# A change to a kernel

A Trainium2 kernel in raw Bass. Each change is traced through the code before it is run; then its result is given, and at the end why.

## The inputs

From the reference program:

~~~python
kernel_name = 'mk_recurrent_d2_jaxref_r8_56ee85'
~~~

The reference program's inputs, by name, type and shape:

~~~text
L0_attn_x: float32 [4, 1024, 128]
L0_attn_Wq: float32 [128, 128]
L0_attn_Wk: float32 [128, 128]
L0_attn_Wv: float32 [128, 128]
L0_attn_Wproj: float32 [128, 128]
L0_attn_lq1: float32 [8]
L0_attn_lk1: float32 [8]
L0_attn_lq2: float32 [8]
L0_attn_lk2: float32 [8]
L0_ffn_w_gate: float32 [352, 128]
L0_ffn_w_up: float32 [352, 128]
L0_ffn_w_down: float32 [128, 352]
L1_attn_Wq: float32 [128, 128]
L1_attn_Wk: float32 [128, 128]
L1_attn_Wv: float32 [128, 128]
L1_attn_Wo: float32 [128, 128]
L1_attn_norm_const: float32 [1, 16, 1, 1]
L1_ffn_wg: float32 [8, 128]
L1_ffn_w1: float32 [8, 256, 128]
L1_ffn_w3: float32 [8, 256, 128]
L1_ffn_w2: float32 [8, 128, 256]
~~~

## The kernel

This version passes the check below. Parts that the changes do not touch are left out, as marked.

~~~python
import math
from contextlib import ExitStack, contextmanager
import numpy as np
import concourse.bass as bass
from concourse import mybir
F32 = mybir.dt.float32
F16 = mybir.dt.float16
U32 = mybir.dt.uint32
ALU = mybir.AluOpType
ACT = mybir.ActivationFunctionType
AX = mybir.AxisListType
ds = bass.ds
P = 128
BATCH, T, C = 4, 1024, 128
# ... lines 15 to 32 left out
SETS, SET = 2, BATCH // 2
SLOTS = (SET * 2 * T + EXPERTS * (P - 1)) // P
ROW = C + 1
# ... lines 36 to 54 left out
def once(eng, sem, count):
    if not (isinstance(count, int) and count <= 0):
        eng.wait_ge(sem, count)
@contextmanager
def phase(nc, label):
    sems = []
    with ExitStack() as ctx:
        def sb(name, cols, dt=F32):
            return ctx.enter_context(nc.sbuf_tensor(f"{label}_{name}", [P, cols], dt))[:, :]
        def bank(name, banks=1, dt=F32):
            return ctx.enter_context(nc.psum_tensor(f"{label}_{name}", [P, banks * (512 if dt == F32 else 1024)], dt))[:, :]
        def sem(name):
            sems.append(nc.alloc_semaphore(name=f"{label}_{name}"))
# ... lines 68 to 71 left out
def load_x(eng, io, m, b, start=0, end=KB):
    src = io["L0_attn_x"].rearrange("b (t p) c -> b p t c", p=P)[b]
    dst = m.x[:, b * T:(b + 1) * T].rearrange("p (t c) -> p t c", c=C)
    return eng.dma_start(dst[:, start:end], src[:, start:end])
def project_phase(nc, io, m):
    with phase(nc, "project") as (sb, bank, sem), ExitStack() as ctx:
# ... lines 78 to 103 left out
        for gu in range(2):
            jobs.append([(fp4_ratio[0:r, (3 * gu + i) * P:(3 * gu + i + 1) * P], r, P) for i, (_, r) in enumerate(ICH)])
# ... lines 106 to 119 left out
        qk_psum = qkv4[:, :, 0:2 * C].rearrange("p t (h d) -> p t h d", d=HD)
        part = [[x.rearrange("p (h s d) -> p h s d", s=4, d=HD) for x in pair] for pair in parts]
# ... lines 122 to 127 left out
        def run(eng, body, after=lambda u: None):
# ... lines 129 to 141 left out
        def _(dve):
            def body(a, b, c, d):
# ... lines 144 to 150 left out
                if a:
                    g, odd = a
                    once(dve, normed, g)
# ... lines 154 to 166 left out
                if c:
                    g, odd = c
                    dve.wait_ge(turned, g + 1)
                    once(dve, k_low, g)
# ... lines 171 to 177 left out
                if a:
# ... lines 179 to 182 left out
                    once(dve, xn_saved[odd], (g - odd) * 8)
                    once(dve, x_turned, g - 1)
# ... lines 185 to 215 left out
            def keep_weights(j):
# ... lines 217 to 219 left out
                else:
                    for i, (_, r) in enumerate(ICH):
                        ins = nc.vector.tensor_copy(m.down_w[0:r, i * P:(i + 1) * P], ps_w[0:r, i * P:(i + 1) * P])
                ins.then_inc(w_kept, 1)
            def after(u):
                if u == -2:
                    centre_values()
                    dve.wait_ge(ident_made, 1)
                    nc.vector.tensor_copy(m.ident16, m.ident).then_inc(ident_made, 1)
# ... lines 229 to 243 left out
        def _(sp):
# ... lines 245 to 264 left out
        def _(pool):
# ... lines 266 to 274 left out
            nc.gpsimd.memset(m.ident, 0.0).then_inc(const_made, 1)
            nc.gpsimd.memset(m.block_mask, 1.0).then_inc(const_made, 1)
            pool.wait_ge(const_made, 2)
            nc.gpsimd.affine_select(out=m.ident, in_=m.ident, compare_op=ALU.not_equal, fill=1.0, base=0,
# ... lines 279 to 287 left out
        def _(act):
# ... lines 289 to 294 left out
            def body(a, b, c, d):
# ... lines 296 to 300 left out
                if b:
                    g, odd = b
                    for h in range(2):
                        act.wait_ge(qkv_made[h], g + 1)
                        tiles = slice(h * GT // 2, (h + 1) * GT // 2)
                        nc.scalar.activation(sq.rearrange("p (t c) -> p t c", t=GT)[:, tiles], qkv4[:, tiles, 0:2 * C],
                                             ACT.Square).then_inc(squared, 1)
                        dst = m.v[:, ds((g - odd) * (T // 2), T)].rearrange("p (w t d) -> p t w d", w=PAIRS, d=C // PAIRS)
                        nc.scalar.activation(dst[:, odd * GT + h * GT // 2:odd * GT + (h + 1) * GT // 2],
                                             qkv4[:, tiles, 2 * C:3 * C].rearrange("p t (w d) -> p t w d", d=C // PAIRS),
# ... lines 311 to 338 left out
        def _(pe):
            def turn_quads(group, quads):
                g, odd = group
                for q in quads:
                    if q >= 2:
                        pe.wait_ge(qk_kept[q - 2], g + 1)
                    else:
                        once(pe, qk_kept[q + 2], g)
# ... lines 347 to 351 left out
            def body(a, b, c, d):
                if b:
# ... lines 354 to 357 left out
                    for h in range(2):
                        once(pe, half_normed[h], g)
                        once(pe, v_kept[h], g)
                        for j in range(h * GT // 2, (h + 1) * GT // 2):
                            ins = nc.tensor.matmul(qkv4[:, j, 0:3 * C], xn_t[odd][:, j * P:(j + 1) * P],
                                                   m.att_w[:, 0:3 * C], start=True, stop=True)
# ... lines 364 to 371 left out
                if a:
                    g, odd = a
                    pe.wait_ge(normed, g + 1)
                    once(pe, xt_kept, g)
                    for j in range(GT):
                        ins = nc.tensor.transpose(ps_xt[:, j * P:(j + 1) * P], xn[odd][:, j * P:(j + 1) * P], m.ident)
# ... lines 378 to 380 left out
            def after(u):
# ... lines 382 to 385 left out
                once(pe, w_kept, j)
                at = 0
                for src, rows, cols in jobs[j]:
                    ins = nc.tensor.transpose(ps_w[0:cols, at:at + rows], src, m.ident[0:rows, 0:rows])
# ... lines 390 to 431 left out
def attention_phase(nc, io, m):
    with phase(nc, "attend") as (sb, bank, sem), ExitStack() as ctx:
# ... lines 434 to 463 left out
        s_made, exp_made = ([[sem(f"{n}{k}_{p}") for p in range(2)] for k in range(NU)] for n in ("s_made", "exp_made"))
# ... lines 465 to 505 left out
        def _(sp):
# ... lines 507 to 520 left out
        def _(pool):
# ... lines 522 to 529 left out
            def mask(it, k):
                slot, u = divmod(k, NU)
                for pair in range(2):
                    pool.wait_ge(exp_made[u][pair], 2 * it + slot + 1)
                    pool.sem_inc(mask_go, 1)
                    for _, _, at, _ in UNITS[u][1]:
# ... lines 536 to 539 left out
            def square_heads(it):
                once(pool, head_var_made, it)
# ... lines 542 to 544 left out
            def quad(it, slot, last=False, heads_of=None):
                for u, (qc, segs) in enumerate(UNITS):
                    k = slot * NU + u
                    if u == 3 and not last:
                        once(pool, pv_made[NU - 1], 2 * it + slot)
# ... lines 550 to 573 left out
        def _(act):
            def exp(it, k, pair):
# ... lines 576 to 579 left out
                else:
                    once(act, pv_made[NU + u - PROBS // 2], 2 * it + slot)
# ... lines 582 to 602 left out
        def _(dve):
# ... lines 604 to 619 left out
            def place(it, n):
# ... lines 621 to 626 left out
                if n == 1:
                    dve.wait_ge(x_turned, it + 1)
                    once(dve, up_made, 4 * it)
# ... lines 630 to 679 left out
        def _(pe):
            def wait_free(it, *use):
# ... lines 682 to 688 left out
                elif user[0] == "gate":
                    once(pe, h_made, 4 * it + user[1] + 1)
                else:
                    once(pe, exp_made[user[1] % NU][user[2]], 2 * it + user[1] // NU + 1)
            def turn_x(it):
# ... lines 694 to 699 left out
                for i in range(GT):
                    ins = nc.tensor.transpose(dst[:, i * P:(i + 1) * P], xq[:, i * P:(i + 1) * P], m.ident)
# ... lines 702 to 715 left out
            def values(it, k):
# ... lines 717 to 720 left out
                if segs[0][0] == 0:
                    if qc >= 1:
                        pe.wait_ge(o_kept[qc - 1], 2 * it + slot + 1)
                    else:
                        once(pe, o_kept[NQC - 1], 2 * it + slot)
# ... lines 726 to 743 left out
            def turn_hidden(it, i):
                pe.wait_ge(hq_made, 4 * it + i + 1)
                once(pe, g_made, 4 * it + i)
                for c, (s, r) in enumerate(ICH):
                    ins = nc.tensor.transpose(ps_f[0:r, c * P:(c + 1) * P], hq[:, s:s + r], m.ident)
# ... lines 749 to 782 left out
def scatter_rows(pool, m, rows, scattered):
    for t, c in rows:
        g, j = divmod(t, SET * T // P)
        pool.indirect_dma_start(m.slots, bass.IndirectOffsetOnAxis(m.slot_index[g][c][:, j:j + 1], 0),
                                m.rows[c][:, t * ROW:(t + 1) * ROW], None).then_inc(scattered, 16)
def linear_phase(nc, io, m):
    with phase(nc, "linear") as (sb, bank, sem), ExitStack() as ctx:
        TB = T // P
        HT = 2
        PARTS = TB // HT
# ... lines 793 to 801 left out
        qk_sq = sb("qk_square", HT * 2 * C)
        qk = sb("qk1", TB * 2 * C)
# ... lines 804 to 806 left out
        LG, SG, TS = TB * EXPERTS, SET * TB * EXPERTS, SET * TB
# ... lines 808 to 811 left out
        before, earlier = sb("tokens_before", P), sb("experts_before", EXPERTS * EXPERTS)
# ... lines 813 to 819 left out
        after = sb("next_expert", BODIES, U32)
        slot1, slot2 = sb("slot1", TS), sb("slot2", TS)
        ps_f, ps_b, ps_c = bank("ps_f", 2), bank("ps_b", 2), bank("ps_c", 4)
# ... lines 823 to 835 left out
        qkv_made, qk_squared, v_kept, nsum_made, nroot_made, nrec_made, qk_normed = (
            [sem(f"{n}{i}") for i in range(PARTS)] for n in (
                "qkv_made", "qk_squared", "v_kept", "nsum_made", "nroot_made", "nrec_made", "qk_normed"))
        kv_made, kv_masked, kvo_made, kvo_kept = (sem(n) for n in ("kv_made", "kv_masked", "kvo_made", "kvo_kept"))
        q_turned, qt_kept, s_made, s_kept = (sem(n) for n in ("q_turned", "qt_kept", "s_made", "s_kept"))
# ... lines 841 to 844 left out
        c4 = ps_c.rearrange("p (t c) -> p t c", c=512)
        qk_tile = qk.rearrange("p (t c) -> p t c", c=2 * C)
        batch = lambda x, u: x[:, u * T:(u + 1) * T]
        of_set = lambda x, u: x[:, u % SET * LG:(u % SET + 1) * LG]
        row = lambda c, t: m.rows[c][:, t * ROW:(t + 1) * ROW]
        token = lambda t: m.rows[0][:, t * ROW:t * ROW + C]
# ... lines 851 to 853 left out
        def bank_pair(part):
            return c4[:, (part % 2) * HT:(part % 2 + 1) * HT]
# ... lines 856 to 863 left out
        def _(sp):
# ... lines 865 to 868 left out
            for u in range(BATCH):
                for h in range(2):
                    sp.wait_ge(normed[h], u + 1)
                once(sp, row_copied, 16 * u)
                sp.dma_start(rows[1][:, u * TB:(u + 1) * TB, 0:C],
                             rows[0][:, u * TB:(u + 1) * TB, 0:C]).then_inc(row_copied, 16)
# ... lines 875 to 881 left out
        def _(dve):
# ... lines 883 to 886 left out
            def turn_heads(u):
                dve.wait_ge(head_normed, u + 1)
                once(dve, proj_made, u)
# ... lines 890 to 904 left out
            def norm_terms(u):
                dve.wait_ge(sdev_made, u + 1)
                once(dve, normed[1], u)
# ... lines 908 to 935 left out
            def norm_qk(u, part):
# ... lines 937 to 939 left out
                if part == 0:
                    once(dve, q_turned, u)
                dve.wait_ge(v_kept[part], u + 1)
                dst = qk_tile[:, part * HT:(part + 1) * HT].rearrange("p t (h d) -> p t h d", d=HD)
                nc.vector.scalar_tensor_tensor(out=dst, in0=bcast(nrec.rearrange("p (t h) -> p t h", t=HT), 3, HD), scalar=1e12,
                                               in1=bank_pair(part)[:, :, 0:2 * C].rearrange("p t (h d) -> p t h d", d=HD),
                                               op0=ALU.min, op1=ALU.mult).then_inc(qk_normed[part], 1)
            def mask_kv(u):
                dve.wait_ge(kv_made, u + 1)
                nc.vector.tensor_tensor(kv, ps_b[:, 0:P], m.block_mask, ALU.mult).then_inc(kv_masked, 1)
            def place_pairs(g):
                dve.wait_ge(rank_made, g + 1)
                then(nc.vector.tensor_scalar(n_tiles, ps_b[:, 512 + SG:512 + SG + EXPERTS], P / 2 - 0.5, 1.0 / P, ALU.add, ALU.mult), g, 12)
# ... lines 953 to 957 left out
                then(nc.vector.scalar_tensor_tensor(out=grid(place), in0=bcast(first, 1, TS), scalar=float(P),
                                                    in1=grid(ps_b[:, 512:512 + SG]), op0=ALU.mult, op1=ALU.add), g, 16)
# ... lines 960 to 1005 left out
            def turn(u, heads=True, tokens=True, result=True):
# ... lines 1007 to 1027 left out
                if u % SET == SET - 1:
                    place_pairs(u // SET)
# ... lines 1030 to 1034 left out
        def _(pool):
# ... lines 1036 to 1038 left out
            def scatter(n, end):
                pool.wait_ge(row_copied, 16 * SET)
# ... lines 1041 to 1043 left out
            for c in range(2):
                nc.gpsimd.iota(m.rows[c].bitcast(U32).rearrange("p (t c) -> p t c", c=ROW)[:, :, C], pattern=[[2 * P, TILES]],
# ... lines 1046 to 1060 left out
            def turn(u, heads=True, tokens=True, result=True):
                if tokens:
                    add_x(u + 1)
                if heads:
                    normalise_heads(u + 2)
                if u == SET - 1:
                    scatter(0, NOW)
                if u == SET:
                    scatter(NOW, 2 * TS)
            normalise_heads(1)
            add_x(0)
            pool.wait_ge(row_marked, 2)
            run(pool, turn)
            pool.wait_ge(row_copied, 16 * BATCH)
            pool.wait_ge(index_made, SETS)
            pool.sem_inc(scatter_go, 1)
            scatter_rows(pool, m, [(t, c) for t in range(TS, TS + SOON) for c in range(2)], soon_scattered)
            pool.wait_ge(scattered, 16 * 2 * TS)
            pool.wait_ge(soon_scattered, 16 * 2 * SOON)
        @block.scalar
        def _(act):
            def dev(u):
                act.wait_ge(mom_made, u + 1)
                nc.scalar.activation(sdev, moments.rearrange("p (t k) -> p t k", k=2)[:, :, 1], ACT.Sqrt,
                                     bias=m.eps_ln[:, 0:1]).then_inc(sdev_made, 1)
            def norm(u):
                act.wait_ge(shift_made, u + 1)
                for h in range(2):
                    for j in half(h):
                        ins = nc.scalar.activation(token(u * TB + j), m.x[:, u * T + j * P:u * T + (j + 1) * P], ACT.Identity,
                                                   bias=shift[:, j:j + 1], scale=rstd[:, j:j + 1])
                    ins.then_inc(normed[h], 1)
            def keep_x(u, h):
                cols = slice(h * T // 2, (h + 1) * T // 2)
                act.wait_ge(x_turned[h], u + 1)
                nc.scalar.activation(xt[:, cols], ps_f[:, cols], ACT.Copy).then_inc(xt_kept[h], 1)
            def square_qk(u, part):
                act.wait_ge(qkv_made[part], u + 1)
                if part >= 1:
                    act.wait_ge(nsum_made[part - 1], u + 1)
                else:
                    once(act, nsum_made[PARTS - 1], u)
                nc.scalar.activation(qk_sq.rearrange("p (t c) -> p t c", t=HT), bank_pair(part)[:, :, 0:2 * C],
                                     ACT.Square).then_inc(qk_squared[part], 1)
                nc.scalar.activation(v[:, part * HT * P:(part + 1) * HT * P].rearrange("p (t c) -> p t c", t=HT),
                                     bank_pair(part)[:, :, 2 * C:3 * C], ACT.Copy).then_inc(v_kept[part], 1)
            def root_qk(u, part):
                act.wait_ge(nsum_made[part], u + 1)
                nc.scalar.activation(nroot, nsum, ACT.Sqrt).then_inc(nroot_made[part], 1)
            def keep_kvo(u):
                act.wait_ge(kvo_made, u + 1)
                nc.scalar.activation(kvo, ps_b[:, P:2 * P], ACT.Copy).then_inc(kvo_kept, 1)
            def keep_q(u):
                act.wait_ge(q_turned, u + 1)
                nc.scalar.activation(q_t, ps_b, ACT.Copy).then_inc(qt_kept, 1)
            def keep_s(u):
                act.wait_ge(s_made, u + 1)
                nc.scalar.activation(batch(m.s1, u), ps_b, ACT.Copy).then_inc(s_kept, 1)
            nc.scalar.activation(hdev, m.head_var, ACT.Sqrt, bias=m.eps_head[:, 0:1],
                                 scale=1.0 / (2 * HD * (1.0 - LAMBDA_INIT) ** 2)).then_inc(hdev_made, 1)
            dev(0), norm(0), keep_x(0, 0), keep_x(0, 1), square_qk(0, 0), root_qk(0, 0)
            def turn(u, heads=True, tokens=True, result=True):
                square_qk(u, 1)
                root_qk(u, 1)
                if result:
                    keep_s(u - 1)
                square_qk(u, 2)
                root_qk(u, 2)
                if tokens:
                    dev(u + 1)
                square_qk(u, 3)
                if tokens:
                    norm(u + 1)
                    keep_x(u + 1, 0)
                root_qk(u, 3)
                if tokens:
                    keep_x(u + 1, 1)
                    square_qk(u + 1, 0)
                keep_kvo(u)
                if tokens:
                    root_qk(u + 1, 0)
                keep_q(u)
            run(act, turn)
# ... lines 1144 to 1149 stand in the diff
                for j in range(TB):
                    ins = nc.tensor.matmul(ps_f[:, j * P:(j + 1) * P], y_t[:, j * P:(j + 1) * P], m.att_w[:, 3 * P:4 * P],
                                           start=True, stop=True)
# ... lines 1153 to 1158 stand in the diff
                    ins.then_inc(x_turned[h], 1)
            def route_logits(u):
# ... lines 1161 to 1172 stand in the diff
                    once(pe, qk_normed[PARTS + part - 2], u)
                for j in range(HT):
                    tile = part * HT + j
                    ins = nc.tensor.matmul(bank_pair(part)[:, j, 0:3 * C], xt[:, tile * P:(tile + 1) * P], m.att_w[:, 4 * P:7 * P],
                                           start=True, stop=True)
                ins.then_inc(qkv_made[part], 1)
            def count_ranks(g):
                pe.wait_ge(hot_made, SET * (g + 1))
                pe.wait_ge(s_kept, SET * (g + 1) - 1)
                rank = ps_b[:, 512:512 + SG + EXPERTS]
                nc.tensor.matmul(rank, before16, hot, start=True, stop=False)
                for j in range(1, TS + 1):
                    ins = nc.tensor.matmul(rank[:, j * EXPERTS:SG + EXPERTS], ones16, hot[:, 0:SG + EXPERTS - j * EXPERTS],
# ... lines 1186 to 1208 stand in the diff
                pe.wait_ge(qt_kept, u + 1)
# ... lines 1210 to 1217 stand in the diff
                if tokens:
                    project(u + 1)
                project_qkv(u, 1)
# ... lines 1221 to 1234 stand in the diff
                multiply_kvo(u)
                turn_q(u)
            run(pe, turn)
            attend(BATCH - 1)
def expert_phase(nc, io, out, m):
    with phase(nc, "expert") as (sb, bank, sem), ExitStack() as ctx:
        SB = BODY
        TT = 4
        HANDS = SET * T // P // TT
        READY = -(-SLOTS // SB) + 1
        EARLY = 5
        gap_exp, w_1, w_2 = sb("gap_exp", TILES), sb("weight1", TILES), sb("weight2", TILES)
        x_in = m.x_pairs
        x_t = [sb(f"x_t{i}", P) for i in range(3)]
        th, silu = [sb(f"tanh{i}", EI) for i in range(3)], [sb(f"silu{i}", EI) for i in range(3)]
        act_e, act_t = [sb(f"hidden{i}", EI) for i in range(3)], [sb(f"hidden_t{i}", EI) for i in range(2)]
        y_out = [sb(f"y_out{i}", TRIO * P) for i in range(2)]
        goal, spare = sb("goal", SETS * SLOTS, U32), sb("spare_row", BODY, U32)
        goal_now = [sb(f"goal_now{i}", TRIO, U32) for i in range(2)]
        y_in = [sb(f"y_in{k}", 2 * TT * P) for k in range(HANDS)]
        y_sum, ty, res = ([sb(f"{n}{k}", TT * P) for k in range(HANDS)] for n in ("y_sum", "y_tanh", "result"))
        ps_h = [bank(f"ps_h{i}") for i in range(3)]
        ps_x, ps_a = ([bank(f"{n}{i}") for i in range(2)] for n in ("ps_x", "ps_a"))
        ps_y = bank("ps_y")
        weigh, rows_scattered, spare_made = sem("weigh"), sem("rows_scattered"), sem("spare_made")
        x_loaded = [sem(f"x_loaded{i}") for i in range(2)]
        x_turned, xt_kept, h_made, th_made, silu_made, a_made, a_turned, at_kept, y_made, y_kept = (
            [sem(f"{n}{i}") for i in range(SB)] for n in (
                "x_turned", "xt_kept", "h_made", "th_made", "silu_made", "a_made", "a_turned", "at_kept", "y_made", "y_kept"))
        goal_kept, goal_set, y_sent = ([sem(f"{n}{i}") for i in range(2)] for n in ("goal_kept", "goal_set", "y_sent"))
        y_loaded, weighed1, weighed2, summed, ty_made, gated, scaled, res_made, stored = (
            [sem(f"{n}{k}") for k in range(HANDS)] for n in (
                "y_loaded", "weighed1_", "weighed2_", "summed", "ty_made", "gated", "scaled", "res_made", "stored"))
        send_go = sem("send_go")
        y_v = m.outputs[SPARE:SPARE + 2 * BATCH * T].rearrange("(n p) c -> p n c", p=P)
        out_v = out.rearrange("b (t p) c -> p (b t) c", p=P)
        by_tile = lambda x: x.rearrange("p (t c) -> p t c", c=C)
        x_tile = lambda s: x_in[s // TRIO][:, s % TRIO * ROW:s % TRIO * ROW + C]
        choice = lambda k, w: y_in[k].rearrange("p (t w c) -> p t w c", w=2, c=C)[:, :, w]
        FIRST_SENT = (-(-SLOTS // TRIO) + 1) // 2, -(-SLOTS // TRIO) // 2
        def first_tile(k, n):
            return TT * n if k == 0 else TT * (HANDS + k)
        def tiles_of(x, k, n):
            return x[:, ds(first_tile(k, n), TT)]
        def run(eng, pairs, rest):
            pairs(0, first=True)
            with eng.Fori(1, READY) as b:
                pairs(b)
            with eng.Fori(READY, READY + HANDS) as b:
                pairs(b, tok=b - READY)
            for b in range(READY + HANDS, BODIES):
                pairs(b, last=b == BODIES - 1)
            rest(BODIES - 1)
        last_hands = [(k, HANDS if k == 0 else 0) for k in range(HANDS)]
        block = ctx.enter_context(nc.Block())
        @block.sync
        def _(sp):
            def load_next(b, wait_rows=False):
                for i in range(2):
                    sp.wait_ge(x_turned[TRIO * i + TRIO - 1], b + 1)
                    sp.wait_ge(goal_kept[i], b + 1)
                    if wait_rows and i == SLOTS // TRIO % 2:
                        sp.wait_ge(rows_scattered, 16 * 2 * (SET * T // P - SOON))
                    load_tiles(sp, m, b + 1, i).then_inc(x_loaded[i], 16)
            def load_y(k, n):
                once(sp, summed[k], n)
                sp.dma_start(by_tile(y_in[k]), y_v[:, ds(2 * first_tile(k, n), 2 * TT)]).then_inc(y_loaded[k], 16)
            def store(k, n):
                sp.wait_ge(res_made[k], n + 1)
                sp.dma_start(out_v[:, ds(first_tile(k, n), TT)], by_tile(res[k])).then_inc(stored[k], 16)
            SECOND = SLOTS // SB
            load_next(0)
            with sp.Fori(1, SECOND - 1) as b:
                load_next(b)
            load_next(SECOND - 1, wait_rows=True)
            for b in range(SECOND, READY):
                load_next(b)
            for i in range(2):
                sp.wait_ge(y_sent[i], 16 * TRIO * FIRST_SENT[i])
            load_y(0, 0)
# ... lines 1315 to 1337 left out
        def _(pool):
            def send(b, i):
                pool.wait_ge(goal_kept[i], b + 1)
                once(pool, y_sent[i], 16 * TRIO * b)
# ... lines 1342 to 1349 left out
            def weigh_first(k, n):
                pool.wait_ge(weigh, 4)
                pool.wait_ge(y_loaded[k], 16 * n + 16)
                nc.gpsimd.tensor_tensor(choice(k, 0), choice(k, 0), bcast(tiles_of(w_1, k, n), 2, C), ALU.mult).then_inc(weighed1[k], 1)
# ... lines 1354 to 1357 left out
            later = [(t, c) for t in range(SET * T // P + SOON, TILES) for c in range(2)]
# ... lines 1359 to 1379 left out
        def _(dve):
# ... lines 1381 to 1387 left out
            def keep_goal(b, i):
                once(dve, x_loaded[i], 16 * b)
                nc.vector.tensor_tensor(goal[:, ds(BODY * b + TRIO * i, TRIO)],
                                        x_in[i].bitcast(U32).rearrange("p (j c) -> p j c", c=ROW)[:, :, C],
                                        spare[:, TRIO * i:TRIO * (i + 1)], ALU.max).then_inc(goal_kept[i], 1)
            def keep_y(b, s):
                dve.wait_ge(y_made[s], b + 1)
                if s % TRIO == 0:
                    once(dve, y_sent[s // TRIO], 16 * TRIO * b)
                nc.vector.tensor_copy(y_out[s // TRIO][:, s % TRIO * P:(s % TRIO + 1) * P], ps_y[:, 0:P]).then_inc(y_kept[s], 1)
            def weigh_second(k, n):
                dve.wait_ge(y_loaded[k], 16 * n + 16)
                nc.vector.tensor_tensor(choice(k, 1), choice(k, 1), bcast(tiles_of(w_2, k, n), 2, C), ALU.mult).then_inc(weighed2[k], 1)
# ... lines 1401 to 1404 left out
            def finish(k, n):
# ... lines 1406 to 1409 left out
                once(dve, stored[k], 16 * n)
# ... lines 1411 to 1446 left out
        def _(act):
# ... lines 1448 to 1489 left out
        def _(pe):
            def turn_x(b, s):
                if s % TRIO == 0:
                    once(pe, x_loaded[s // TRIO], 16 * b)
                if s >= 2:
                    pe.wait_ge(xt_kept[s - 2], b + 1)
                else:
                    once(pe, xt_kept[SB + s - 2], b)
                nc.tensor.transpose(ps_x[s % 2][:, 0:P], x_tile(s), m.ident).then_inc(x_turned[s], 1)
            def up(b, s, expert):
# ... lines 1500 to 1502 left out
                else:
                    once(pe, a_made[SB + s - 3], b)
                nc.tensor.matmul(ps_h[s % 3], x_t[s % 3], m.w13[:, ds(expert * (2 * EI), 2 * EI)], start=True,
                                 stop=True).then_inc(h_made[s], 1)
            def turn_a(b, s):
# ... lines 1508 to 1510 left out
                else:
                    once(pe, at_kept[SB + s - 2], b)
                for c in range(2):
                    ins = nc.tensor.transpose(ps_a[s % 2][:, c * P:(c + 1) * P], act_e[s % 3][:, c * P:(c + 1) * P], m.ident)
                ins.then_inc(a_turned[s], 1)
            def down(b, s, expert):
# ... lines 1517 to 1519 left out
                else:
                    once(pe, y_kept[SB - 1], b)
# ... lines 1522 to 1561 left out
def build(nc, io, out):
    with ExitStack() as ctx:
# ... lines 1564 to 1567 left out
        m.outputs = nc.dram_tensor("expert_outputs", (SPARE + 2 * BATCH * T, C), F32, kind="Internal").ap()
# ... lines 1569 to 1571 left out
        m.ident, m.block_mask = sb("ident", P), sb("block_mask", P)
# ... lines 1573 to 1586 left out
        m.slot_index = [[sb(f"slot_index{g}_{c}", SET * T // P, U32) for c in range(2)] for g in range(SETS)]
# ... lines 1588 to 1600 left out
def laid_out(given):
    subs = [given[n].reshape(PAIRS, QUADS, 2, HD, C).transpose(0, 2, 1, 3, 4).reshape(C, C).T
            for n in ("L0_attn_Wq", "L0_attn_Wk")]
    proj = given["L0_attn_Wproj"].T.reshape(PAIRS, QUADS, 2 * HD, C).transpose(1, 0, 2, 3).reshape(C, C)
    att = [*subs, given["L0_attn_Wv"].T, proj, *(given[n].T for n in ("L1_attn_Wq", "L1_attn_Wk", "L1_attn_Wv", "L1_attn_Wo"))]
    up = np.concatenate([given["L1_ffn_w1"], given["L1_ffn_w3"]], axis=1)
    down = given["L1_ffn_w2"].reshape(EXPERTS, C, EI // P, P)
    return {"att_w_laid": np.concatenate(att, axis=1), "w13_laid": up.transpose(2, 0, 1).reshape(C, EXPERTS * 2 * EI),
            "w2_laid": down.transpose(3, 0, 2, 1).reshape(P, EXPERTS * EI), "wg_laid": given["L1_ffn_wg"].T}
def kernel(**inputs):
# ... lines 1611 to 1623 left out
    out = nc.dram_tensor("out", (BATCH, T, C), F32, kind="ExternalOutput").ap()
    build(nc, io, out)
    return run_bass_kernel_spmd(nc, [arrays], core_ids=[0]).results[0]["out"]
~~~

## The check

Each version is built for the chip and then run in the instruction-level simulator with its race detector on. The run must end, and the outputs must be finite and agree with the reference within bounds. A version can fail by a data race, a semaphore race, a deadlock, NaN or inf, wrong values, a read of memory that it has not written, or a refusal by the build. The simulator fills memory that was never written with NaN and refuses most reads of bytes that still belong to an earlier tile. The race detector takes semaphore waits and drains, with what follows from them, as order. Queue order serves between TensorE's matmuls and transposes, except in the row-tile case below; on another engine it does not order a compute instruction's write after an earlier compute instruction's read, whatever the distance. It also counts as data races, when nothing orders them, two engines on one PSUM bank and 32-partition quadrant, reads included; two matmuls from different row tiles of one tiling mode into one bank and quadrant; and two Pool instructions in which different Q7 cores both read or both write the same 16 partitions, the cores being counted from each operand's start partition. A wait on an engine's compute instruction covers its earlier compute instructions. Most reads of SBUF or PSUM bytes last written under another tensor's name are refused, padding included.

## Change 1, to the kernel above

~~~diff
--- before.py
+++ after.py
@@ -1144,6 +1144,9 @@
             keep_s(BATCH - 1)
         @block.tensor
         def _(pe):
+            def stay_awake(n):
+                for _ in range(n):
+                    nc.tensor.matmul(ps_b[:, 512:512 + P], m.ident, m.ident, start=True, stop=True)
             def project(u):
                 pe.wait_ge(y_turned, u + 1)
                 once(pe, route[0], u)
@@ -1153,6 +1156,7 @@
                 ins.then_inc(proj_made, 1)
             def turn_x(u):
                 for h in range(2):
+                    stay_awake(5 if h == 0 else 1)
                     pe.wait_ge(normed[h], u + 1)
                     for j in half(h):
                         ins = nc.tensor.transpose(ps_f[:, j * P:(j + 1) * P], token(u * TB + j), m.ident)
@@ -1161,12 +1165,16 @@
                 if u == 0:
                     pe.wait_ge(wg_loaded, 16)
                 for h in range(2):
+                    stay_awake(1)
                     pe.wait_ge(xt_kept[h], u + 1)
                     for j in half(h):
                         ins = nc.tensor.matmul(ps_f[:, j * EXPERTS:(j + 1) * EXPERTS], xt[:, j * P:(j + 1) * P], m.wg,
                                                start=True, stop=True)
                 ins.then_inc(logits_made, 1)
             def project_qkv(u, part):
+                if part == PARTS - 1:
+                    once(pe, s_kept, u)
+                    stay_awake(3)
                 if part >= 2:
                     pe.wait_ge(qk_normed[part - 2], u + 1)
                 else:
@@ -1186,23 +1194,27 @@
                                            start=False, stop=j == TS)
                 ins.then_inc(rank_made, 1)
             def multiply_kv(u, part):
+                if part == PARTS - 2:
+                    stay_awake(4)
                 pe.wait_ge(qk_normed[part], u + 1)
                 pe.wait_ge(v_kept[part], u + 1)
-                if part == 0:
-                    once(pe, s_kept, u)
                 for j in range(part * HT, (part + 1) * HT):
                     ins = nc.tensor.matmul(ps_b[:, 0:P], v[:, j * P:(j + 1) * P], qk_tile[:, j, C:2 * C],
                                            start=j == 0, stop=j == TB - 1)
                 if part == PARTS - 1:
                     ins.then_inc(kv_made, 1)
             def turn_q(u):
-                pe.wait_ge(kvo_kept, u + 1)
                 if u % SET == SET - 1:
                     pe.wait_ge(route[16], u // SET + 1)
+                else:
+                    stay_awake(2)
+                pe.wait_ge(kvo_kept, u + 1)
                 for j in range(TB):
                     ins = nc.tensor.transpose(ps_b[:, j * P:(j + 1) * P], qk_tile[:, j, 0:C], m.ident)
                 ins.then_inc(q_turned, 1)
             def multiply_kvo(u):
+                if u % SET < SET - 1:
+                    stay_awake(2)
                 pe.wait_ge(kv_masked, u + 1)
                 nc.tensor.matmul(ps_b[:, P:2 * P], kv, m.att_w[:, 7 * P:8 * P], start=True, stop=True).then_inc(kvo_made, 1)
             def attend(u):
@@ -1210,8 +1222,10 @@
                 for j in range(TB):
                     ins = nc.tensor.matmul(ps_b[:, j * P:(j + 1) * P], q_t[:, j * P:(j + 1) * P], kvo, start=True, stop=True)
                 ins.then_inc(s_made, 1)
+            stay_awake(10)
             pe.wait_ge(const_made, 6)
             project(0)
+            stay_awake(15)
             turn_x(0)
             route_logits(0), project_qkv(0, 0)
             def turn(u, heads=True, tokens=True, result=True):
@@ -1221,14 +1235,14 @@
                 if result:
                     attend(u - 1)
                 project_qkv(u, 2)
-                if u % SET == SET - 1:
-                    count_ranks(u // SET)
                 project_qkv(u, 3)
                 for part in range(PARTS - 1):
                     multiply_kv(u, part)
                 if tokens:
                     turn_x(u + 1)
                     route_logits(u + 1)
+                if u % SET == SET - 1:
+                    count_ranks(u // SET)
                 multiply_kv(u, PARTS - 1)
                 if tokens:
                     project_qkv(u + 1, 0)
~~~

### Trace

1. The diff, hunk by hunk.
- Hunk 1: new `stay_awake(n)`, n matmuls `m.ident` × `m.ident` into `ps_b[:, 512:512 + P]` (second bank of `ps_b`, columns 512..639), `start=True, stop=True`, no semaphore.
- Hunk 2: `stay_awake(5 or 1)` in `turn_x`, before the wait on `normed[h]`.
- Hunk 3: `stay_awake(1)` in `route_logits` before `xt_kept[h]`; in `project_qkv` part 3, `once(pe, s_kept, u)` and `stay_awake(3)`.
- Hunk 4: `stay_awake(4)` in `multiply_kv` part 2; the `s_kept` wait leaves part 0; `turn_q` moves `kvo_kept` below the `route[16]` wait and gains `stay_awake(2)` on even u; `multiply_kvo` gains `stay_awake(2)` on even u.
- Hunk 5: `stay_awake(10)` before `const_made`, `stay_awake(15)` after `project(0)`.
- Hunk 6: `count_ranks` moves to just before `multiply_kv(u, PARTS - 1)`.

2. Constants. TB = 8, HT = 2, PARTS = 4, SET = 2, TS = 16. `ps_b` is [128, 1024] fp32: bank A is columns 0..511, bank B is 512..1023. EXPERTS is left out; `rank` lies in bank B from column 512.

3. Legality of the new matmul. Both operands are `m.ident`, an F32 [128, 128] SBUF tile written in `project_phase` by `memset` and `affine_select`; the output is 128 fp32 columns inside one bank. The operands are legal. The phase exit that orders `m.ident` for this phase (lines 68 to 71) is left out; the transposes in `turn_x` read the same tile.

4. Users of bank B. TensorE: `count_ranks`, `turn_q` (j = 4..7), `attend` (j = 4..7), `stay_awake`. ScalarE: `keep_q` and `keep_s`, which copy all of `ps_b`. VectorE: `place_pairs`, steps 12 and 16. Bank A alone: `multiply_kv`, `multiply_kvo`, `mask_kv`, `keep_kvo`. The Trainium skill, "PSUM — Partial Sum Buffer", states that two engines on one bank and quadrant collide even at disjoint columns, so each dummy must be ordered against those three readers.

5. Prologue. `stay_awake(10)`, `stay_awake(15)` and the dummies in `turn_x(0)` and `route_logits(0)` precede `turn_q(0)`. The first reader of bank B is `keep_q(0)`, behind `q_turned >= 1`, which `turn_q(0)` raises later on the TensorE queue. No reader is open in the prologue.

6. Turn u = 0 (`run` is left out; `result` is taken as false here since `attend(-1)` has no meaning). `once(pe, s_kept, 0)` emits nothing. Dummies in `project_qkv(0, 3)`, `multiply_kv(0, 2)`, `turn_x(1)`, `route_logits(1)`, `multiply_kvo(0)`, `turn_q(0)` all come before the transposes of `turn_q(0)`. Does the dummy in `turn_q`, ahead of `kvo_kept`, meet `keep_kvo`? That reads `ps_b[:, P:2 * P]`, bank A; the dummy writes bank B. Likewise `mask_kv` reads `ps_b[:, 0:P]`. Different banks.

7. Turn u = 1. Is `keep_q(0)` finished before the next dummy? `project(2)` and `project_qkv(1, 1)` hold no dummy. `attend(0)` waits `qt_kept >= 1`, then overwrites both banks and raises `s_made` to 1. `keep_s(0)` reads both banks. The next dummy is in `project_qkv(1, 3)`, behind `once(pe, s_kept, 1)`, which `keep_s(0)` meets. That line closes it, and also covers `multiply_kv(1, 0)`, which lost its own wait but follows on the same queue.

8. Can the earlier `s_kept` wait block? On ScalarE, `keep_s(u - 1)` follows `square_qk(u, 1)` and `root_qk(u, 1)`, which need `qkv_made[1]`, issued before `attend(u - 1)`. In the old code `count_ranks` waited `s_kept >= 1` at this place for u = 1, and `root_qk(u, 1)` depends on VectorE work for part 1, which `project_qkv(u, 3)` needs anyway through `qk_normed[1]`. No cycle forms.

9. Rank data, g = 0. New order in turn 1: `turn_x(2)`, `route_logits(2)` with dummies, then `count_ranks(0)`, `multiply_kv(1, 3)`, `project_qkv(2, 0)`, `multiply_kvo(1)`, `turn_q(1)`. After `count_ranks`: `multiply_kv` part 3 has no dummy (only part 2); `project_qkv` part 0 has none; `multiply_kvo(1)` has none since 1 % 2 < 1 is false; `turn_q(1)` takes the `route[16] >= 1` wait before any write. So `place_pairs(0)` reads unspoilt ranks, and step 16, the later of its two printed PSUM reads, is waited for. Lines 960 to 1005 are left out.

10. Accumulation groups. Does a dummy's `start=True` break the `multiply_kv` group open from j = 0 to j = 7? The same skill page states that the flag clears the bits of the bank holding the output only; the group is in bank A, the dummy in bank B. `count_ranks` now starts inside that open group as well, with `start=True` on bank B. Its own group (first matmul covers all of `rank`, j = 1..16 accumulate) has no dummy inside it. Both sums stay intact.

11. Does the later `count_ranks` form a cycle? It waits `hot_made >= 2` and `s_kept >= 1`, both of which were met at the earlier position without the TensorE work now placed before it, and `hot` for a later token batch is the next question. VectorE's `place_pairs(u // SET)` stands last in its printed `turn` and waits `rank_made`. TensorE work now before `count_ranks(0)` needs `qk_normed[0..2] >= 2`, `normed >= 3`, `xt_kept >= 3`. If VectorE produces `qk_normed[0..2]` and what ScalarE needs for the other two within turn 1 before `place_pairs`, nothing blocks; lines 1007 to 1027 are left out. ScalarE's turn 1 holds `norm(2)` and `keep_x(2, h)`, whose `shift_made` belongs to the `tokens` part of the same turn. The printed lines show no cycle.

12. Can VectorE overwrite `hot` for u = 2 before `count_ranks(0)` reads it? `route_logits(2)` now precedes that read. The writer of `hot` is left out. `hot_made >= SET * (g + 1)` is awaited in turn 1, and routing for batch 2 placed in VectorE's turn 2 would follow `place_pairs(0)`, behind `rank_made`. Where it stands cannot be read from the printed lines; this stays open.

13. Turn u = 2. `attend(1)` waits `qt_kept >= 2`; `once(pe, s_kept, 2)` precedes the first dummy; all later dummies precede the `turn_q(2)` transposes, and `place_pairs(0)` was closed by `route[16]` in turn 1. The swap of waits in `turn_q` keeps both before the transposes.

14. Turn u = 3, no tokens. `s_kept >= 3`, dummies in `project_qkv(3, 3)` and `multiply_kv(3, 2)`, then `count_ranks(1)` with `hot_made >= 4`, `s_kept >= 3`, `route[16] >= 2` in `turn_q(3)`, and `attend(3)` behind `qt_kept >= 4`. No dummy follows. Each semaphore keeps its incrementing engines and its counts.

15. Weighing. No fault is shown by the printed lines. The riskiest new access is `stay_awake(3)` in `project_qkv(u, 3)` writing bank B after `keep_s(u - 1)`, closed by `once(pe, s_kept, u)` directly above it; the ranks are protected by the even-u conditions and the `route[16]` wait. The open points, a race on `hot` first and a VectorE order cycle second, rest on omitted lines. The version is expected to pass.

Verdict before the run: it passes the check (chance of passing: 80 in 100).

### Result

The version passed the check. It also gave the right result on a Trainium2 chip.

## Why change 1 passed

A near version failed with a data race:

~~~text
PsumBankConflict: PSUM bank conflict (core 0): PE WRITE(linear_ps_c) and the earlier Activation READ(linear_ps_c) both use PSUM bank 4, partitions 0-31, and nothing orders them: the earlier instruction is Activation instruction #507 and engine PE is only synchronized with Activation instructions through #505.
Prior Instruction I-4143 : ACT Activation out=[dt.float32@linear_v1_set:[[1024, 128], [1, 256]]] in=[dt.float32@linear_ps_c_set+256:[[2048, 128], [512, 2], [1, 128]], 0, 1, 0] func=ActivationFunctionType.Copy  update:S[linear_v_kept0]++1
[cut]
~~~

From that version to this one (the hunks that bear on the fault; 4 others are left out):

~~~diff
--- before.py
+++ after.py
@@ -1147,5 +1147,5 @@
             def stay_awake(n):
                 for _ in range(n):
-                    nc.tensor.matmul(c4[:, 0, 3 * C:4 * C], m.ident, m.ident, start=True, stop=True)
+                    nc.tensor.matmul(ps_b[:, 512:512 + P], m.ident, m.ident, start=True, stop=True)
             def project(u):
                 pe.wait_ge(y_turned, u + 1)
@@ -1173,6 +1173,8 @@
                 ins.then_inc(logits_made, 1)
             def project_qkv(u, part):
+                if part == PARTS - 1:
+                    once(pe, s_kept, u)
+                    stay_awake(3)
                 if part >= 2:
-                    stay_awake(3)
                     pe.wait_ge(qk_normed[part - 2], u + 1)
                 else:
~~~

In the near version the idle matmuls of `stay_awake` write columns that no other printed instruction uses, yet they still occupy a PSUM bank. The deciding rule is in the Trainium skill, "PSUM — Partial Sum Buffer": two engines on one bank and quadrant collide even at disjoint columns. The message agrees.

The near version aimed them at `c4[:, 0, 3 * C:4 * C]`, columns 384..511 of the first `ps_c` bank. `square_qk(u, 0)` reads columns 256..383 there and raises `v_kept[0]`, as the message shows. The message does not name the TensorE instruction. It is likely the dummy in `project_qkv(0, 2)`, placed above `pe.wait_ge(qk_normed[part - 2], u + 1)`. The real matmuls below that wait are safe in both versions, because `norm_qk` waits on `v_kept[part]` before raising `qk_normed[part]`.

This version writes `ps_b[:, 512:512 + P]`, whose bank is read by `keep_q`, `keep_s` and `place_pairs`. The tightest place is `stay_awake(3)` in `project_qkv(u, 3)`, closed by `once(pe, s_kept, u)` directly above it; `attend` has already waited on `qt_kept`. No dummy lies between `count_ranks` and the `route[16]` wait, since the two later calls run on even u alone. Removing either guard: not run.

The trace in hindsight. Step 4 listed the readers of the second `ps_b` bank, and step 7 decided the case with `once(pe, s_kept, 1)` ahead of the first dummy; step 9 closed the ranks.

Steps 3, 6, 9, 11 and 12 rested on left-out lines, and step 6 guessed that `result` is false at u = 0. Step 8 argued the absence of a cycle loosely, through unprinted VectorE code. The pass settles both open doubts for the check: no race on `hot` (step 12) and no cycle around the moved `count_ranks` (step 11).

To carry over. When idle matmuls are added to keep TensorE busy, list every ScalarE and VectorE read or write of the whole target bank, not only of its columns, and find the wait that precedes each dummy. A dummy placed above an existing wait is not covered by it.
